# A change to a kernel

A Trainium2 kernel in raw Bass. Each change is traced through the code before it is run; then its result is given, and at the end why.

## The inputs

The reference program's inputs, by name, type and shape:

~~~text
x: float32 [6250, 128]
src: int32 [106250]
dst: int32 [106250]
edge_attr_3: float32 [106250, 3]
edge_attr_64: float32 [106250, 64]
edge_weight: float32 [106250]
L0_gnn_virt_h: float32 [1, 128]
L0_gnn_virt_edge_index: int32 [2, 1]
L0_gnn_Wq: float32 [128, 128]
L0_gnn_bq: float32 [128]
L0_gnn_Wk: float32 [128, 128]
L0_gnn_bk: float32 [128]
L0_gnn_Wv: float32 [128, 128]
L0_gnn_bv: float32 [128]
L1_gnn_W1n: float32 [128, 128]
L1_gnn_b1n: float32 [128]
L1_gnn_W2n: float32 [128, 128]
L1_gnn_b2n: float32 [128]
L1_gnn_W1e: float32 [64, 128]
L1_gnn_b1e: float32 [128]
L1_gnn_W2e: float32 [128, 128]
L1_gnn_b2e: float32 [128]
L1_gnn_gin_eps: float32 []
L1_gnn_rms_w: float32 [128]
L2_gnn_W_up0: float32 [32, 32]
L2_gnn_W_up1: float32 [32, 32]
L2_gnn_mlp_w0: float32 [8, 64]
L2_gnn_mlp_b0: float32 [64]
L2_gnn_mlp_w1: float32 [64, 64]
L2_gnn_mlp_b1: float32 [64]
L2_gnn_mlp_w2: float32 [64, 128]
L2_gnn_mlp_b2: float32 [128]
L2_gnn_W_out0: float32 [64, 32]
L2_gnn_W_out1: float32 [64, 32]
L3_gnn_W_src: float32 [128, 128]
L3_gnn_b_src: float32 [128]
L3_gnn_W_dst: float32 [128, 128]
L3_gnn_b_dst: float32 [128]
L3_gnn_W_v: float32 [128, 128]
L3_gnn_b_v: float32 [128]
~~~

## The kernel

This version passes the check below. Parts that the changes do not touch are left out, as marked.

~~~python
from contextlib import ExitStack
import concourse.bass as bass
from concourse import mybir
P = 128
N_NODES = 6250
N_EDGES = 106250
D = 128
N_TILES = -(-N_NODES // P)
N_CHUNKS = -(-N_EDGES // P)
GROUP = 4
SLOTS = 4
N_GROUPS = -(-(N_CHUNKS + N_TILES - 1) // (GROUP * SLOTS)) * SLOTS
N_ITEMS = GROUP * N_GROUPS
ITEM_TILES = -(-N_ITEMS // P)
ITEMS_PAD = ITEM_TILES * P
BLOCK = 7
N_BLOCKS = N_TILES // BLOCK
assert N_BLOCKS * BLOCK == N_TILES
FULL_TILES = N_NODES // P
REST = N_NODES - FULL_TILES * P
HEADS0, HDIM0 = 8, 16
ED = 64
MUL, NB, RH = 32, 8, 64
SQ3 = 3.0 ** 0.5
AVG = 16.0
FAR = 1 << 20
LOW = -3.0e38
LN_EPS = 1e-5
RMS_EPS = 1.1920929e-07
F32 = mybir.dt.float32
I32 = mybir.dt.int32
ALU = mybir.AluOpType
ACT = mybir.ActivationFunctionType
AX = mybir.AxisListType
DVE_ENGINE = mybir.EngineType.DVE
PE_ENGINE = mybir.EngineType.PE
SP_ENGINE = mybir.EngineType.SP
ds = bass.ds
CLIPPED = "the setup clips tiles and chunks to their tables"
W0 = 128 + HEADS0 + 1
# ... lines 41 to 43 left out
ACC_W = max(W0, W1, W2, W3)
class Counter:
    def __init__(self, sem, by=1):
        self.sem, self.by, self.at, self.per, self.round = sem, by, 0, 0, 0
    def did(self, instruction):
        instruction.then_inc(self.sem, self.by)
        self.at += self.by
        return self, self.at
def wait(engine, *marks):
    last = {}
    for counter, at in marks:
        last[counter] = max(at, last.get(counter, 0))
    for counter, at in last.items():
        engine.wait_ge(counter.sem, counter.round * counter.per + at)
def rounds(nc, counters, engines, n, body, ready):
    for c in counters:
        c.at = c.per = c.round = 0
# ... lines 61 to 63 left out
    with nc.Fori(1, n) as b:
        for c in counters:
            c.round, c.at = b, 0
        for e in engines:
            for c in counters:
                if c.per:
                    e.wait_ge(c.sem, b * c.per)
            e.wait_ge(ready, 1)
        body(b)
    for c in counters:
        assert c.at == c.per
class Phase(ExitStack):
    def __init__(self, nc, tag):
        super().__init__()
        self.nc, self.tag, self.sems = nc, tag, []
    def sb(self, name, shape, dt=F32):
        return self.enter_context(self.nc.sbuf_tensor(f"{self.tag}_{name}", shape, dt))
    def sem(self, name):
        self.sems.append(self.nc.alloc_semaphore(f"{self.tag}_{name}"))
        return self.sems[-1]
    def end(self):
        self.nc.all_engine_barrier()
        self.nc.clear_and_free_semaphores(self.sems)
        self.nc.all_engine_barrier()
class Group:
    def __init__(self, i, slot):
        self.i, self.slot, self.n = i, slot, i * SLOTS + slot
        self.r2 = slot % 2
        self.old = lambda k: not isinstance(self.n, int) or self.n >= k
def pipeline(nc, stages):
    depth = max(lag for lag, _ in stages)
    assert depth <= SLOTS
    def step(i, v):
        for lag, fn in stages:
            u = v - lag
            g = Group(i + u // SLOTS, u % SLOTS)
            if isinstance(g.n, int) and not 0 <= g.n < N_GROUPS:
                continue
            fn(g)
# ... lines 103 to 109 left out
def build(nc, a):
    PE, V, A, G, SP = nc.tensor, nc.vector, nc.scalar, nc.gpsimd, nc.sync
    ENGINES = (PE, V, A, G, SP)
    root = ExitStack()
    def dram(name, shape, dt=F32):
        return nc.dram_tensor(name, shape, dt).ap()
    first_col = dram("dst_heads", [2, ITEMS_PAD], I32)
    item_rows = dram("item_rows", [2, ITEMS_PAD], I32)
    local_d = dram("local_d", [P, ITEMS_PAD])
    local_last_d = dram("local_last_d", [P, ITEMS_PAD])
    src_d = dram("src_d", [P, ITEMS_PAD], I32)
    rhat_d = dram("rhat_d", [P, ITEMS_PAD, 3])
    reset_d = dram("reset_d", [ITEMS_PAD // GROUP, GROUP * P])
    emb_d = dram("emb_d", [ITEMS_PAD // 2, NB, 2, P])
    kv_t = dram("kv_t", [N_TILES * P, 2 * D])
    x1_t = dram("x1_t", [N_TILES * P, D + 1])
    up_t = dram("up_t", [N_TILES * P, D])
    fs_t = dram("fs_t", [N_TILES * P, D])
    fsv_t = dram("fsv_t", [N_TILES * P, 2 * D])
    def by_tile(table):
        return table.rearrange("(t p) d -> p t d", p=P)
    def sb(ctx, name, shape, dt=F32):
        return ctx.enter_context(nc.sbuf_tensor(name, shape, dt))
    x = sb(root, "x", [P, N_TILES, D])
    acc = sb(root, "acc", [P, N_TILES, ACC_W])
    ident = sb(root, "ident", [P, P])
    node_iota = sb(root, "node_iota", [P, P])
    ones_row = sb(root, "ones_row", [1, P])
    tile_of = sb(root, "tile_of", [1, ITEMS_PAD], I32)
    bank = [root.enter_context(nc.psum_tensor(f"bank{i}", [P, 512], F32)) for i in range(8)]
    def counters(ctx):
        return lambda name, by=1: Counter(ctx.sem(name), by)
    def setup():
        with Phase(nc, "set") as ctx:
            make = counters(ctx)
            pe, v, act, g = make("pe"), make("v"), make("act"), make("g")
            dma = lambda name: make(name, 16)
            d_x, d_head, d_items, d_out = dma("d_x"), dma("d_head"), dma("d_items"), dma("d_out")
            d_rows, d_tile = dma("d_rows"), dma("d_tile")
# ... lines 149 to 192 left out
            before = sb(ctx, "before", [P, N_CHUNKS])
            jump = sb(ctx, "jump", [P, N_CHUNKS])
            wait(PE, ident_ready, m0, m)
            for k, (r, lo) in enumerate([(1, 0), (1, 512), (3, 0), (3, 512)]):
                hi = min(lo + 512, N_CHUNKS)
                m = pe.did(PE.matmul(bank[k][:, 0:hi - lo], ones_row[:], row[:, r, lo:hi], start=True, stop=True))
# ... lines 199 to 241 left out
            assert (6 + NB) * ITEMS_PAD <= N_TILES * ACC_W
            reset = sb(ctx, "reset", [P, ITEM_TILES, P])
            tmp = sb(ctx, "tmp", [P, 2, ITEM_TILES, P])
            wait(V, rows_in)
# ... lines 246 to 248 left out
            for q in range(ITEM_TILES):
                m = v.did(V.tensor_scalar(by_item[:, 0, q, :], dst[:, q, 1:P + 1], tile_base[:, q:q + 1], None,
                                          ALU.subtract))
            mb = v.did(V.tensor_tensor(reset[:], dst[:, :, 1:P + 1], dst[:, :, 0:P], ALU.not_equal))
            mc = v.did(V.tensor_tensor(tmp[:, 0], dst[:, :, 1:P + 1], dst[:, :, 2:P + 2], ALU.not_equal))
            wait(V, m, mb, mc)
            m_reset = v.did(V.tensor_scalar(reset[:], reset[:], LOW, None, ALU.mult))
            m = v.did(V.scalar_tensor_tensor(out=tmp[:, 1], in0=by_item[:, 0], scalar=1.0, in1=tmp[:, 0],
                                             op0=ALU.add, op1=ALU.mult))
# ... lines 258 to 276 left out
            wait(SP, m_reset)
            d_out.did(SP.dma_start(reset_d.rearrange("g (i e) -> (g i) e", i=GROUP)
                                   .rearrange("(q p) e -> p q e", p=P), reset[:]))
            table_f = [sb(ctx, f"table{k}", [P, ITEMS_PAD]) for k in range(2)]
            table_src = sb(ctx, "table_src", [P, ITEMS_PAD], I32)
# ... lines 282 to 323 left out
    def node_phase(tag, body, weights=()):
        with Phase(nc, tag) as ctx:
            k = NodePhase(ctx)
            k.load(weights(ctx, k) if weights else [])
            body_fn = body(ctx, k)
            V.memset(k.small[:], 0.0).then_inc(k.ready, 1)
            V.wait_ge(k.ready, 1)
            rounds(nc, k.all, (PE, V, A), N_BLOCKS, body_fn, k.ready)
            for e in ENGINES:
                for c in k.all:
                    e.wait_ge(c.sem, c.per * N_BLOCKS)
            ctx.end()
    class NodePhase:
        def __init__(self, ctx):
            self.ctx, self.sb, self.ready = ctx, ctx.sb, ctx.sem("ready")
            make = counters(ctx)
            self.pe, self.v, self.act = make("pe"), make("v"), make("act")
            self.out = make("out", 16)
            self.w = make("w", 16)
            self.prep = make("prep")
            self.all = [self.pe, self.v, self.act, self.out]
            self.small = ctx.sb("small", [P, 4, BLOCK])
            self.square = ctx.sb("square", [P, BLOCK, D])
        def load(self, pairs):
            for to, of in pairs:
                self.w.did(SP.dma_start(to, of))
            if pairs:
                for e in ENGINES:
                    wait(e, (self.w, self.w.at))
        def prepare(self, engine, instruction):
            wait(engine, self.prep.did(instruction))
        def prepared(self):
            for e in ENGINES:
                wait(e, (self.prep, self.prep.at))
        def then(self, engine, *marks):
            wait(engine, *marks)
            engine.wait_ge(self.ready, 1)
        def transpose(self, of, to, ready, banks):
            wait(PE, *ready)
            done = []
            for n, (lo, hi) in enumerate(((0, 4), (4, BLOCK))):
                for j in range(lo, hi):
                    m = PE.transpose(bank[banks[n]][:, (j - lo) * P:(j - lo + 1) * P], of[:, j, :], ident[:])
                m = self.pe.did(m)
                wait(A, m)
                done.append(self.act.did(A.activation(
                    to[:, lo:hi, :], bank[banks[n]][:, 0:(hi - lo) * P].rearrange("p (t d) -> p t d", d=P),
                    ACT.Copy)))
            return done
        def project(self, pairs, ready, banks):
            wait(PE, *ready)
            out = []
            for n, (lo, hi) in enumerate(((0, 4), (4, BLOCK))):
                for j in range(lo, hi):
                    for k, (xt, w) in enumerate(pairs):
                        m = PE.matmul(bank[banks[n]][:, (j - lo) * P:(j - lo + 1) * P], xt[:, j, :], w,
                                      start=(k == 0), stop=(k == len(pairs) - 1))
                out.append((slice(lo, hi), bank[banks[n]][:, 0:(hi - lo) * P].rearrange("p (t d) -> p t d", d=P),
                            self.pe.did(m)))
            return out
        def moment(self, of, ready, eps, col):
            wait(A, *ready)
            m = self.act.did(A.activation(self.square[:], of, ACT.Square))
            wait(V, m)
# ... lines 388 to 395 left out
            return m
        def layernorm(self, z, to, ready):
            wait(V, *ready)
            m = self.v.did(V.tensor_reduce(self.small[:, 0, :], z, AX.X, ALU.add))
            wait(V, m)
            m = self.v.did(V.tensor_scalar(self.small[:, 0, :], self.small[:, 0, :], 1.0 / D, None, ALU.mult))
            wait(V, m)
            m = self.v.did(V.tensor_tensor(z, z, spread(self.small[:, 0, :]), ALU.subtract))
            m = self.moment(z, [m], LN_EPS, 1)
            wait(V, m)
            return self.v.did(V.tensor_tensor(to, z, spread(self.small[:, 1, :]), ALU.mult))
    def spread(col, width=D):
        return col.unsqueeze(2).to_broadcast([P, col.shape[1], width])
    def tiles_of(row):
        return row.unsqueeze(1).to_broadcast([P, BLOCK, row.shape[1]])
    def vec_row(v):
        return v.rearrange("(a n) -> a n", a=1).to_broadcast([P, v.shape[0]])
    def vec_col(v):
        return v.rearrange("(n a) -> n a", a=1)
    def project0(queries):
        def weights(ctx, k):
            k.wqkv, k.bqkv = k.sb("w3", [P, 3 * D]), k.sb("b3", [P, 3 * D])
            pairs = []
            for n, name in enumerate(("k", "v", "q")):
                pairs.append((k.wqkv[:, n * D:(n + 1) * D], a[f"L0_gnn_W{name}"]))
                pairs.append((k.bqkv[:, n * D:(n + 1) * D], vec_row(a[f"L0_gnn_b{name}"])))
            return pairs
        def make(ctx, k):
            xin, xt, kv = k.sb("xin", [P, BLOCK, D]), k.sb("xt", [P, BLOCK, D]), k.sb("kv", [P, BLOCK, 2 * D])
            def body(b):
                own = ds(b * BLOCK, BLOCK)
                m = k.act.did(A.activation(xin[:], x[:, own, :], ACT.Copy))
                ready = k.transpose(xin, xt, [m], (0, 1))
                done = project3(k, xt, ready, k.wqkv, k.bqkv, kv, queries[:, own, :])
                k.then(SP, *done)
                k.out.did(SP.dma_start(by_tile(kv_t)[:, own, :], kv[:]))
            return body
        node_phase("proj0", make, weights)
    def project3(k, xt, ready, w, bias, first, rest):
        wait(PE, *ready)
        done = []
        for j in range(BLOCK):
            b = 2 + j % 6
            if j >= 6:
                wait(PE, done[2 * (j - 6) + 1])
            m = k.pe.did(PE.matmul(bank[b][:, 0:3 * D], xt[:, j, :], w[:], start=True, stop=True))
            wait(V, m)
            done.append(k.v.did(V.tensor_tensor(first[:, j, :], bank[b][:, 0:2 * D], bias[:, 0:2 * D], ALU.add)))
            done.append(k.v.did(V.tensor_tensor(rest[:, j, :], bank[b][:, 2 * D:3 * D], bias[:, 2 * D:3 * D],
                                                ALU.add)))
        return done
    def after0(inv_root_deg):
        def make(ctx, k):
            z, t1 = k.sb("z", [P, BLOCK, D]), k.sb("t1", [P, BLOCK, D + 1])
            zs = k.sb("zs", [P, 2, BLOCK, HEADS0])
            def body(b):
                own = ds(b * BLOCK, BLOCK)
                m = k.v.did(V.tensor_scalar(zs[:, 0], acc[:, own, D:D + HEADS0], 1e-6, None, ALU.add))
                mb = k.v.did(V.tensor_scalar(k.small[:, 2, :], acc[:, own, D + HEADS0], 1.0, None, ALU.max))
                wait(A, mb)
                ma = k.act.did(A.activation(k.small[:, 3, :], k.small[:, 2, :], ACT.Sqrt))
                wait(V, m, ma)
                m = k.v.did(V.reciprocal(zs[:, 1], zs[:, 0]))
                mr = k.v.did(V.reciprocal(k.small[:, 2, :], k.small[:, 3, :]))
                wait(V, m, mr)
                mi = k.v.did(V.tensor_copy(inv_root_deg[:, own], k.small[:, 2, :]))
                for j in range(BLOCK):
                    m = k.v.did(V.tensor_tensor(
                        z[:, j, :].rearrange("p (h c) -> p h c", h=HEADS0),
                        acc[:, ds(b * BLOCK + j, 1), 0:D].rearrange("p a (h c) -> p (a h) c", h=HEADS0),
                        spread(zs[:, 1, j, :], HDIM0), ALU.mult))
                wait(V, m, mi)
                m = k.v.did(V.tensor_tensor(z[:], z[:], x[:, own, :], ALU.add))
                m = k.layernorm(z[:], x[:, own, :], [m])
                wait(V, m)
                k.v.did(V.tensor_tensor(t1[:, :, 0:D], x[:, own, :], spread(k.small[:, 2, :]), ALU.mult))
                m = k.v.did(V.tensor_copy(t1[:, :, D:D + 1], k.small[:, 2, :].unsqueeze(2)))
                k.then(SP, m)
                k.out.did(SP.dma_start(by_tile(x1_t)[:, own, :], t1[:]))
            return body
        node_phase("after0", make)
    def after1(inv_root_deg):
        def weights(ctx, k):
            k.w2e, k.w1n, k.w2n, k.up = (k.sb(n, [P, D]) for n in ("w2e", "w1n", "w2n", "up"))
            k.b2e, k.b2n, k.rms = (k.sb(n, [P, D]) for n in ("b2e", "b2n", "rms"))
            k.b1n, k.eps = k.sb("b1n", [P, 1]), k.sb("eps", [P, 1])
            k.prepare(G, G.memset(k.up[:], 0.0))
            k.prepared()
            pairs = [(k.w2e[:], a["L1_gnn_W2e"]), (k.w1n[:], a["L1_gnn_W1n"]), (k.w2n[:], a["L1_gnn_W2n"]),
                     (k.b2e[:], vec_row(a["L1_gnn_b2e"])), (k.b2n[:], vec_row(a["L1_gnn_b2n"])),
                     (k.rms[:], vec_row(a["L1_gnn_rms_w"])), (k.b1n[:], vec_col(a["L1_gnn_b1n"])),
                     (k.eps[:], a["gin_eps"].to_broadcast([P, 1])),
                     (k.up[0:MUL, 0:MUL], a["L2_gnn_W_up0"])]
            pairs += [(k.up[MUL + c:P:3, MUL + MUL * c:2 * MUL + MUL * c], a["L2_gnn_W_up1"]) for c in range(3)]
            return pairs
        def make(ctx, k):
# ... lines 492 to 495 left out
            def body(b):
                own = ds(b * BLOCK, BLOCK)
                m = k.act.did(A.activation(h[:], acc[:, own, D + 1:W1], ACT.Copy))
                mx = k.act.did(A.activation(x1[:], x[:, own, :], ACT.Copy))
                mb = k.v.did(V.tensor_copy(k.small[:, 2, :], acc[:, own, D]))
                ready = k.transpose(h, ht, [m], (0, 1))
                wait(V, mb)
                for j in range(BLOCK):
                    m = k.v.did(V.tensor_scalar(z[:, j, :], k.b2e[:], k.small[:, 2, j:j + 1], None, ALU.mult))
                wait(V, m)
                m = k.v.did(V.tensor_tensor(z[:], z[:], acc[:, own, 0:D], ALU.add))
                for part, ps, done in k.project([(ht, k.w2e[:])], ready, (2, 3)):
                    wait(V, m, done)
                    ms = k.v.did(V.tensor_tensor(z[:, part, :], z[:, part, :], ps, ALU.add))
                wait(V, ms)
                m = k.v.did(V.tensor_tensor(z[:], z[:], spread(inv_root_deg[:, own]), ALU.mult))
                wait(V, m, mx)
                m = k.v.did(V.scalar_tensor_tensor(out=h[:], in0=x1[:], scalar=k.eps[:], in1=z[:],
                                                   op0=ALU.mult, op1=ALU.add))
                ready = k.transpose(h, ht, [m], (0, 1))
                wait(PE, *ready)
                hid = []
                for n, (lo, hi) in enumerate(((0, 4), (4, BLOCK))):
                    m = k.pe.did(PE.matmul(bank[4 + n][:, 0:(hi - lo) * P], k.w1n[:],
                                           ht[:, lo:hi, :].rearrange("p t d -> p (t d)"), start=True, stop=True))
                    wait(A, m)
                    hid.append(k.act.did(A.activation(h[:, lo:hi, :].rearrange("p t d -> p (t d)"),
                                                      bank[4 + n][:, 0:(hi - lo) * P], ACT.Relu, bias=k.b1n[:])))
                m = None
                for part, ps, done in k.project([(h, k.w2n[:])], hid, (2, 3)):
                    wait(V, done)
                    ms = k.v.did(V.tensor_tensor(z[:, part, :], ps, x1[:, part, :], ALU.add))
                wait(V, ms)
                m = k.v.did(V.tensor_tensor(z[:], z[:], tiles_of(k.b2n[:]), ALU.add))
                m = k.moment(z[:], [m], RMS_EPS, 2)
                wait(V, m)
                m = k.v.did(V.tensor_tensor(z[:], z[:], spread(k.small[:, 2, :]), ALU.mult))
                wait(V, m)
                m = k.v.did(V.tensor_tensor(z[:], z[:], tiles_of(k.rms[:]), ALU.mult))
                wait(V, m)
                m = k.v.did(V.tensor_tensor(z[:], z[:], x1[:], ALU.add))
                m = k.layernorm(z[:], h[:], [m])
                k.then(A, m)
                mx = k.act.did(A.activation(x[:, own, :], h[:], ACT.Copy))
                ready = k.transpose(h, ht, [m], (0, 1))
                out = []
                for part, ps, done in k.project([(ht, k.up[:])], ready, (2, 3)):
                    wait(V, done)
                    out.append(k.v.did(V.tensor_copy(t2[:, part, :], ps)))
                k.then(SP, *out)
                k.out.did(SP.dma_start(by_tile(up_t)[:, own, :], t2[:]))
            return body
        node_phase("after1", make, weights)
    def after2(at_dst):
        def weights(ctx, k):
            k.raw = k.sb("raw", [P, 2, MUL])
            k.wo = k.sb("wo", [P, 2, D])
            k.w3, k.b3 = k.sb("w3", [P, 3 * D]), k.sb("b3", [P, 3 * D])
            k.prepare(G, G.memset(k.wo[:], 0.0))
            k.prepare(G, G.memset(k.raw[:], 0.0))
            k.prepared()
            pairs = [(k.raw[0:2 * MUL, 0, :], a["L2_gnn_W_out0"]), (k.raw[2 * MUL:P, 0, :], a["L2_gnn_W_out1"]),
                     (k.raw[0:2 * MUL, 1, :], a["L2_gnn_W_out1"]), (k.raw[2 * MUL:P, 1, :], a["L2_gnn_W_out1"])]
            for n, name in enumerate(("src", "v", "dst")):
                pairs.append((k.w3[:, n * D:(n + 1) * D], a[f"W_{name}_t"]))
                pairs.append((k.b3[:, n * D:(n + 1) * D], vec_row(a[f"L3_gnn_b_{name}"])))
            return pairs
        def make(ctx, k):
            scale = (2 * MUL) ** -0.5 / AVG
            k.prepare(V, V.tensor_scalar(k.wo[0:2 * MUL, 0, 0:MUL], k.raw[0:2 * MUL, 0, :], scale, None, ALU.mult))
            for c, (lo, half) in enumerate(((2 * MUL, 0), (0, 1), (2 * MUL, 1))):
                for row, factor in ((lo, scale * SQ3), (lo + MUL, scale)):
                    k.prepare(V, V.tensor_scalar(k.wo[row:row + MUL, half, MUL + c:P:3],
                                                 k.raw[row:row + MUL, half, :], factor, None, ALU.mult))
            k.prepared()
            h, ht, ht2, z, xt = (k.sb(n, [P, BLOCK, D]) for n in ("h", "ht", "ht2", "z", "xt"))
            t3 = k.sb("t3", [P, BLOCK, 2 * D])
            def body(b):
                own = ds(b * BLOCK, BLOCK)
                m = k.act.did(A.activation(h[:], acc[:, own, 0:D], ACT.Copy))
                mb = k.act.did(A.activation(z[:], acc[:, own, D:2 * D], ACT.Copy))
                ready = k.transpose(h, ht, [m], (0, 1)) + k.transpose(z, ht2, [mb], (2, 3))
                for part, ps, done in k.project([(ht, k.wo[:, 0, :]), (ht2, k.wo[:, 1, :])], ready, (4, 5)):
                    wait(V, done)
                    m = k.v.did(V.tensor_tensor(z[:, part, :], ps, x[:, ds(b * BLOCK + part.start,
                                                                         part.stop - part.start), :], ALU.add))
                m = k.layernorm(z[:], h[:], [m])
                k.then(A, m)
                k.act.did(A.activation(x[:, own, :], h[:], ACT.Copy))
                ready = k.transpose(h, xt, [m], (0, 1))
                done = project3(k, xt, ready, k.w3, k.b3, t3, at_dst[:, own, 0:D])
                k.then(SP, *done)
                k.out.did(SP.dma_start(by_tile(fsv_t)[:, own, :], t3[:]))
                k.out.did(SP.dma_start(by_tile(fs_t)[:, own, :], t3[:, :, 0:D]))
            return body
        node_phase("after2", make, weights)
    def maxima(at_dst):
        def make(ctx, k):
            s, r = k.sb("s", [P, BLOCK, D]), k.sb("r", [P, BLOCK, D])
            def body(b):
                own = ds(b * BLOCK, BLOCK)
                m = k.v.did(V.tensor_tensor(s[:], acc[:, own, 0:D], at_dst[:, own, 0:D], ALU.add))
                wait(A, m)
                m = k.act.did(A.activation(r[:], s[:], ACT.Relu, scale=0.8))
                wait(V, m)
                k.v.did(V.scalar_tensor_tensor(out=at_dst[:, own, D:2 * D], in0=s[:], scalar=0.2, in1=r[:],
                                               op0=ALU.mult, op1=ALU.add))
            return body
        node_phase("maxima", make)
    def after3():
        def make(ctx, k):
            z, s, y = (k.sb(n, [P, BLOCK, D]) for n in ("z", "s", "y"))
            def body(b):
                own = ds(b * BLOCK, BLOCK)
                m = k.v.did(V.tensor_scalar(s[:], acc[:, own, D:2 * D], 1e-30, None, ALU.max))
                wait(V, m)
                m = k.v.did(V.reciprocal(z[:], s[:]))
                wait(V, m)
                m = k.v.did(V.tensor_tensor(z[:], z[:], acc[:, own, 0:D], ALU.mult))
                wait(V, m)
                m = k.v.did(V.tensor_tensor(z[:], z[:], x[:, own, :], ALU.add))
                m = k.layernorm(z[:], y[:], [m])
                k.then(A, m)
                k.act.did(A.activation(x[:, own, :], y[:], ACT.Copy))
            return body
        node_phase("after3", make)
        with nc.semaphore("written") as written:
            SP.dma_start(a["out"][0:FULL_TILES * P, :].rearrange("(t p) d -> p t d", p=P),
                         x[:, 0:FULL_TILES, :]).then_inc(written, 16)
            SP.dma_start(a["out"][FULL_TILES * P:N_NODES, :], x[0:REST, FULL_TILES, :]).then_inc(written, 16)
            SP.wait_ge(written, 32)
    class EdgePass:
        def __init__(self, ctx, table, width, sums, local, fixed=()):
            self.ctx, self.sb, self.sem, self.table, self.sums = ctx, ctx.sb, ctx.sem, table, sums
            self.src = self.sb("src", [P, N_ITEMS], I32)
            self.local = self.sb("local", [P, N_ITEMS])
            self.index = self.sb("index", [P, SLOTS, GROUP], I32)
            self.rows = self.sb("rows", [P, SLOTS, GROUP, width])
            self.sel = self.sb("sel", [P, SLOTS, GROUP, P])
            self.s_index = [self.sem(f"index{u}") for u in range(SLOTS)]
            self.s_rows = [self.sem(f"rows{u}") for u in range(SLOTS)]
            self.s_sel = self.sem("sel")
            self.s_sums = self.sem("sums")
            self.s_added = self.sem("added")
            self.s_load = self.sem("load")
            self.loads = 0
            self.zeroed = self.sem("zeroed")
            self.load([(self.src[:], src_d[:, 0:N_ITEMS]), (self.local[:], local[:, 0:N_ITEMS])] + list(fixed))
            G.memset(acc[:, :, 0:sums], 0.0).then_inc(self.zeroed, 1)
            V.wait_ge(self.zeroed, 1)
        def load(self, pairs):
            for to, of in pairs:
                SP.dma_start(to, of).then_inc(self.s_load, 16)
                self.loads += 16
            for e in ENGINES:
                e.wait_ge(self.s_load, self.loads)
        def loaded(self, engine):
            engine.wait_ge(self.s_load, self.loads)
        def gather(self, g, s_free, per=1):
            u = g.slot
            if g.old(SLOTS):
                SP.wait_ge(self.s_rows[u], g.i * 64)
                self.loaded(SP)
            SP.dma_start(self.index[:, u, :], self.src[:, ds(g.n * GROUP, GROUP)]).then_inc(self.s_index[u], 16)
            G.wait_ge(self.s_index[u], (g.i + 1) * 16)
            if g.old(SLOTS):
                G.wait_ge(s_free, (g.n - (SLOTS - 1)) * per)
            self.loaded(G)
            for i in range(GROUP):
                G.indirect_dma_start(out=self.rows[:, u, i, :], out_offset=None, in_=self.table,
                                     in_offset=bass.IndirectOffsetOnAxis(ap=self.index[:, u, i:i + 1], axis=0)
                                     ).then_inc(self.s_rows[u], 16)
        def have_rows(self, engine, g):
            engine.wait_ge(self.s_rows[g.slot], (g.i + 1) * 64)
        def select(self, g):
            if g.old(SLOTS):
                V.wait_ge(self.s_sums, (g.n - (SLOTS - 1)) * GROUP)
            for i in range(GROUP):
                m = V.tensor_scalar(self.sel[:, g.slot, i, :], node_iota[:],
                                    self.local[:, ds(g.n * GROUP + i, 1)], None, ALU.is_equal)
            m.then_inc(self.s_sel, 1)
        def scatter(self, g, parts):
            for i in range(GROUP):
                if g.old(1):
                    PE.wait_ge(self.s_added, (g.n - 1) * GROUP + i + 1)
                for at, rows in parts(i):
                    m = PE.matmul(bank[i][:, at:at + rows.shape[1]], self.sel[:, g.slot, i, :], rows,
                                  start=True, stop=True)
                m.then_inc(self.s_sums, 1)
        def add(self, g):
            tiles = self.tiles(g, DVE_ENGINE)
            for i in range(GROUP):
                V.wait_ge(self.s_sums, g.n * GROUP + i + 1)
                if i or g.old(1):
                    V.wait_ge(self.s_added, g.n * GROUP + i)
                to = acc[:, ds(tiles[i], 1), 0:self.sums]
                V.tensor_tensor(to, to, bank[i][:, 0:self.sums].unsqueeze(1), ALU.add).then_inc(self.s_added, 1)
        def tiles(self, g, engine):
            _, tiles = nc.values_load_multi_w_load_instructions(
                tile_of[0:1, ds(g.n * GROUP, GROUP)], engines=(engine,), min_val=0, max_val=N_TILES - 1,
                skip_runtime_bounds_check_because=CLIPPED)
            return tiles
        def run(self, stages):
            pipeline(nc, stages)
            for e in ENGINES:
                e.wait_ge(self.s_added, N_ITEMS)
            self.ctx.end()
    class Turned:
        def __init__(self, ps, n_bank):
            self.ps, self.bank = ps, n_bank
            self.sel_t = ps.sb("sel_t", [P, 2, GROUP, P])
            self.s_t = ps.sem("t")
            self.s_copied = ps.sem("copied")
        def turn(self, g, s_used):
            PE.wait_ge(self.ps.s_sel, g.n + 1)
            if g.old(1):
                PE.wait_ge(self.s_copied, g.n)
            for i in range(GROUP):
                m = PE.transpose(bank[self.bank][:, i * P:(i + 1) * P], self.ps.sel[:, g.slot, i, :], ident[:])
            m.then_inc(self.s_t, 1)
            A.wait_ge(self.s_t, g.n + 1)
            if g.old(2):
                A.wait_ge(s_used, g.n - 1)
            A.activation(self.sel_t[:, g.r2].rearrange("p i e -> p (i e)"), bank[self.bank][:], ACT.Copy
                         ).then_inc(self.s_copied, 1)
    def quad(b, width=P):
        return bank[b][:, 0:GROUP * width].rearrange("p (i d) -> p i d", i=GROUP)
    def edges0(queries):
        with Phase(nc, "e0") as ctx:
            ps = EdgePass(ctx, kv_t, 2 * D, W0, local_d)
            turned = Turned(ps, 4)
            B_Q, B_S = 5, 6
# ... lines 728 to 737 left out
            def gather(g):
                ps.gather(g, s_msg)
            def front(g):
                ps.select(g)
                turned.turn(g, s_q)
            def scores(g):
# ... lines 744 to 747 left out
                for i in range(GROUP):
                    m = PE.matmul(bank[B_Q][:, i * P:(i + 1) * P], turned.sel_t[:, g.r2, i, :],
                                  queries[:, ds(tiles[i], 1), :].rearrange("p a d -> p (a d)"),
                                  start=True, stop=True)
                m.then_inc(s_q, 1)
                ps.have_rows(V, g)
                V.wait_ge(s_q, g.n + 1)
                if g.old(1):
                    V.wait_ge(s_dots, g.n)
                V.tensor_tensor(prod[:], ps.rows[:, g.slot, :, 0:D], quad(B_Q), ALU.mult).then_inc(s_prod, 1)
                V.wait_ge(s_prod, g.n + 1)
                if g.old(1):
# ... lines 760 to 774 left out
            def sums(g):
                PE.wait_ge(s_msg, g.n + 1)
                ps.scatter(g, lambda i: [(0, msg[:, g.r2, i, :])])
                ps.add(g)
            def message(g):
                V.wait_ge(s_score, 2 * (g.n + 1))
                for i in range(GROUP):
                    m = V.tensor_tensor(msg[:, g.r2, i, 0:D].rearrange("p (h c) -> p h c", c=HDIM0),
                                        ps.rows[:, g.slot, i, D:2 * D].rearrange("p (h c) -> p h c", c=HDIM0),
                                        spread(score[:, i * HEADS0:(i + 1) * HEADS0], HDIM0), ALU.mult)
                m.then_inc(s_msg, 1)
            ps.run([(0, gather), (0, front), (1, scores), (2, sums), (1, message)])
    def edges1():
        with Phase(nc, "e1") as ctx:
            w1 = ctx.sb("w1", [ED + 1, D])
            chunk_of = ctx.sb("chunk", [1, ITEMS_PAD], I32)
            ps = EdgePass(ctx, x1_t, D + 1, W1, local_d,
                          [(w1[0:ED, :], a["L1_gnn_W1e"]),
                           (w1[ED:ED + 1, :], a["L1_gnn_b1e"].rearrange("(a n) -> a n", a=1)),
                           (chunk_of[:], item_rows[1:2, :])])
            attr = ps.sb("attr", [ED + 1, SLOTS, GROUP, P])
            hid = ps.sb("hid", [P, 2, GROUP, D])
            s_attr = [ps.sem(f"attr{u}") for u in range(SLOTS)]
            s_h, s_relu, ones = ps.sem("h"), ps.sem("relu"), ps.sem("ones")
            B_H = (4, 5)
            V.memset(attr[ED:ED + 1, :, :, :], 1.0).then_inc(ones, 1)
            PE.wait_ge(ones, 1)
            def gather(g):
                ps.gather(g, ps.s_sums, GROUP)
                u = g.slot
                if g.old(SLOTS):
                    SP.wait_ge(s_h, g.n - (SLOTS - 1))
                ps.loaded(SP)
                _, chunks = nc.values_load_multi_w_load_instructions(
                    chunk_of[0:1, ds(g.n * GROUP, GROUP)], engines=(SP_ENGINE,), min_val=0, max_val=N_CHUNKS - 1,
                    skip_runtime_bounds_check_because=CLIPPED)
                for i in range(GROUP):
                    SP.dma_start(attr[0:ED, u, i, :], a["attr_rows"][ds(chunks[i], 1), :, :]
                                 .rearrange("a k e -> (a k) e")).then_inc(s_attr[u], 16)
            def hidden(g):
                ps.select(g)
                PE.wait_ge(s_attr[g.slot], (g.i + 1) * 64)
                if g.old(2):
                    PE.wait_ge(s_relu, (g.n - 1) * GROUP)
                for i in range(GROUP):
                    m = PE.matmul(bank[B_H[g.r2]][:, i * P:(i + 1) * P], attr[:, g.slot, i, :], w1[:],
                                  start=True, stop=True)
                m.then_inc(s_h, 1)
                A.wait_ge(s_h, g.n + 1)
                ps.have_rows(A, g)
                if g.old(2):
                    A.wait_ge(ps.s_sums, (g.n - 1) * GROUP)
                for i in range(GROUP):
                    A.activation(hid[:, g.r2, i, :], bank[B_H[g.r2]][:, i * P:(i + 1) * P], ACT.Relu,
                                 scale=ps.rows[:, g.slot, i, D:D + 1]).then_inc(s_relu, 1)
            def sums(g):
                PE.wait_ge(s_relu, (g.n + 1) * GROUP)
                PE.wait_ge(ps.s_sel, g.n + 1)
                ps.have_rows(PE, g)
                ps.scatter(g, lambda i: [(0, ps.rows[:, g.slot, i, :]), (D + 1, hid[:, g.r2, i, :])])
                ps.add(g)
            ps.run([(0, gather), (0, hidden), (1, sums)])
    def edges2():
        with Phase(nc, "e2") as ctx:
# ... lines 839 to 856 left out
            h1 = ps.sb("h1", [2 * RH, 2, 2 * P])
            h2 = ps.sb("h2", [RH + 1, 2, 4 * P])
            w1ss = ps.sb("w1ss", [P, GROUP, MUL])
            u_c = ps.sb("u_c", [P, GROUP, 3, MUL])
            u = ps.sb("u", [P, GROUP, MUL])
            msg = ps.sb("msg", [P, 2, GROUP, W2])
            s_emb = [ps.sem(f"emb{n}") for n in range(SLOTS)]
            s_h1, s_silu1, s_h2, s_silu2, s_w, s_dir = (ps.sem(n) for n in
                                                        ("h1", "silu1", "h2", "silu2", "w", "dir"))
            s_w1ss, s_u_c, s_u, s_msg, ones = (ps.sem(n) for n in ("w1ss", "u_c", "u", "msg", "ones"))
            B_H1, B_H2, B_W, B_DIR = 4, 5, 6, 7
            V.memset(h2[RH:RH + 1, :, :], 1.0).then_inc(ones, 1)
            PE.wait_ge(ones, 1)
            def gather(g):
                ps.gather(g, s_msg)
                if g.old(SLOTS):
                    SP.wait_ge(s_h1, g.n - (SLOTS - 1))
                    ps.loaded(SP)
                SP.dma_start(emb[:, g.slot, :],
                             emb_d[ds(g.n * 2, 2), :, :, :].rearrange("a j b e -> (a j) (b e)")
                             ).then_inc(s_emb[g.slot], 16)
            def hidden1(g):
                PE.wait_ge(s_emb[g.slot], (g.i + 1) * 16)
                if g.old(1):
                    PE.wait_ge(s_silu1, g.n)
                PE.matmul(bank[B_H1][:, 0:2 * P], w0[:], emb[:, g.slot, :], start=True, stop=True
                          ).then_inc(s_h1, 1)
                A.wait_ge(s_h1, g.n + 1)
                if g.old(2):
                    A.wait_ge(s_h2, g.n - 1)
                A.activation(h1[:, g.r2, :], bank[B_H1][:, 0:2 * P], ACT.Silu, bias=b0[:]).then_inc(s_silu1, 1)
            def hidden2(g):
                PE.wait_ge(s_silu1, g.n + 1)
                if g.old(1):
                    PE.wait_ge(s_silu2, g.n)
                for h in range(2):
                    m = PE.matmul(bank[B_H2][0:RH, h * 2 * P:(h + 1) * 2 * P], w1[:, h, :], h1[:, g.r2, :], start=True, stop=True)
                m.then_inc(s_h2, 1)
                A.wait_ge(s_h2, g.n + 1)
                if g.old(2):
                    A.wait_ge(s_w, g.n - 1)
                A.activation(h2[0:RH, g.r2, :], bank[B_H2][0:RH, :], ACT.Silu, bias=b1[:]).then_inc(s_silu2, 1)
            def messages(g):
# ... lines 900 to 908 left out
                to = msg[:, g.r2]
                rows = ps.rows[:, g.slot]
                ss, vv = rows[:, :, 0:MUL], rows[:, :, MUL:].rearrange("p i (c k) -> p i c k", c=3)
                turned_to = to[:, :, 2 * MUL:].rearrange("p i (c s k) -> p i c s k", c=3, s=2)
                direction = bank[B_DIR][:, 0:GROUP * 3].rearrange("p (i c) -> p i c", c=3).unsqueeze(3) \
                    .to_broadcast([P, GROUP, 3, MUL])
                def thrice(t):
                    return t.unsqueeze(2).to_broadcast([P, GROUP, 3, MUL])
                if g.old(1):
                    V.wait_ge(s_msg, g.n)
                V.tensor_scalar(bank[B_DIR][:, 0:GROUP * 3], rhat[:, ds(g.n * GROUP, GROUP), :]
                                .rearrange("p i c -> p (i c)"), 1.0, None, ALU.mult).then_inc(s_dir, 1)
                ps.have_rows(V, g)
# ... lines 922 to 935 left out
            def sums(g):
                PE.wait_ge(s_msg, g.n + 1)
                PE.wait_ge(ps.s_sel, g.n + 1)
                ps.scatter(g, lambda i: [(0, msg[:, g.r2, i, :])])
                ps.add(g)
            ps.run([(0, gather), (3, sums), (0, hidden1), (1, hidden2), (2, messages)])
    def edges3_max():
        with Phase(nc, "e3m") as ctx:
            ps = EdgePass(ctx, fs_t, D, D, local_last_d)
            reset = ps.sb("reset", [P, SLOTS, GROUP * P])
            run = ps.sb("run", [P, 2, GROUP * P])
            back = ps.sb("back", [P, 2, GROUP, P])
            s_reset = [ps.sem(f"reset{u}") for u in range(SLOTS)]
            s_f, s_run, s_b, s_back, start = (ps.sem(n) for n in ("f", "run", "b", "back", "start"))
            B_F, B_B = (4, 5), (6, 7)
            V.memset(run[:], LOW).then_inc(start, 1)
            V.wait_ge(start, 1)
            def gather(g):
                ps.gather(g, s_f)
                if g.old(SLOTS):
                    SP.wait_ge(s_run, g.n - (SLOTS - 1))
                    ps.loaded(SP)
                SP.dma_start(reset[:, g.slot, :], reset_d[ds(g.n, 1), :].to_broadcast([P, GROUP * P])
                             ).then_inc(s_reset[g.slot], 16)
            def forward(g):
                ps.have_rows(PE, g)
                if g.old(2):
                    PE.wait_ge(s_run, g.n - 1)
                for i in range(GROUP):
                    m = PE.transpose(bank[B_F[g.r2]][:, i * P:(i + 1) * P], ps.rows[:, g.slot, i, :], ident[:])
                m.then_inc(s_f, 1)
                ps.select(g)
                V.wait_ge(s_f, g.n + 1)
                V.wait_ge(s_reset[g.slot], (g.i + 1) * 16)
                if g.old(1):
                    V.wait_ge(s_run, g.n)
                if g.old(2):
                    V.wait_ge(s_b, g.n - 1)
                V.tensor_tensor_scan(run[:, g.r2, :], reset[:, g.slot, :], bank[B_F[g.r2]][:],
                                     run[:, 1 - g.r2, GROUP * P - 1:GROUP * P], ALU.add, ALU.max
                                     ).then_inc(s_run, 1)
# ... lines 977 to 989 left out
            def sums(g):
                PE.wait_ge(s_back, g.n + 1)
                PE.wait_ge(ps.s_sel, g.n + 1)
                ps.scatter(g, lambda i: [(0, back[:, g.r2, i, :])])
                ps.add(g)
            ps.run([(0, gather), (0, forward), (1, backward), (2, sums)])
    def edges3(at_dst):
        with Phase(nc, "e3") as ctx:
            ps = EdgePass(ctx, fsv_t, 2 * D, W3, local_d)
            turned = Turned(ps, 4)
            B_A, B_M, B_E = 5, 6, 7
# ... lines 1001 to 1005 left out
            def gather(g):
                if g.old(SLOTS):
                    G.wait_ge(s_a, g.n - (SLOTS - 1))
                ps.gather(g, s_msg)
            def front(g):
                ps.select(g)
                turned.turn(g, s_a)
            def scores(g):
# ... lines 1014 to 1018 left out
                for i in range(GROUP):
                    dst_rows = at_dst[:, ds(tiles[i], 1), :].rearrange("p a d -> p (a d)")
                    cols = slice(i * P, (i + 1) * P)
                    PE.matmul(bank[B_A][:, cols], ident[:], ps.rows[:, g.slot, i, 0:D], start=True, stop=False)
                    PE.matmul(bank[B_A][:, cols], turned.sel_t[:, g.r2, i, :], dst_rows[:, 0:D],
                              start=False, stop=True)
# ... lines 1025 to 1045 left out
            def sums(g):
                PE.wait_ge(s_msg, g.n + 1)
                ps.scatter(g, lambda i: [(0, msg[:, g.r2, i, :])])
                ps.add(g)
            def message(g):
                V.wait_ge(s_exp, 2 * (g.n + 1))
                V.tensor_tensor(msg[:, g.r2, :, 0:D], ps.rows[:, g.slot, :, D:2 * D], quad(B_E), ALU.mult
                                ).then_inc(s_msg, 1)
            ps.run([(0, gather), (0, front), (1, scores), (2, sums), (1, message)])
    with root:
        setup()
        with nc.sbuf_tensor("queries", [P, N_TILES, D], F32) as queries:
            project0(queries)
            edges0(queries)
        with nc.sbuf_tensor("inv_root_deg", [P, N_TILES], F32) as inv_root_deg:
# ... lines 1061 to 1064 left out
        with nc.sbuf_tensor("at_dst", [P, N_TILES, 2 * D], F32) as at_dst:
# ... lines 1066 to 1070 left out
_WEIGHTS = ["L0_gnn_Wq", "L0_gnn_bq", "L0_gnn_Wk", "L0_gnn_bk", "L0_gnn_Wv", "L0_gnn_bv",
# ... lines 1072 to 1075 left out
def kernel(**inputs):
# ... lines 1077 to 1082 left out
    def chunks(v, fill):
        v = np.concatenate([v, np.full((pad,) + v.shape[1:], fill, v.dtype)])
        return v.reshape((N_CHUNKS, P) + v.shape[1:])
# ... lines 1086 to 1101 left out
    aps = {name: nc.dram_tensor(f"in_{name}", v.shape, _mybir.dt.from_np(v.dtype), kind="ExternalInput").ap()
           for name, v in arrays.items()}
    aps["out"] = nc.dram_tensor("out_x", (N_NODES, D), F32, kind="ExternalOutput").ap()
# ... lines 1105 to 1108 left out
~~~

## The check

Each version is built for the chip and then run in the instruction-level simulator with its race detector on. The run must end, and the outputs must be finite and agree with the reference within bounds. A version can fail by a data race, a semaphore race, a deadlock, NaN or inf, wrong values, a read of memory that it has not written, or a refusal by the build. The simulator fills memory that was never written with NaN and refuses most reads of bytes that still belong to an earlier tile.

## Change 1, to the kernel above

~~~diff
--- before.py
+++ after.py
@@ -128,6 +128,9 @@
     fsv_t = dram("fsv_t", [N_TILES * P, 2 * D])
     def by_tile(table):
         return table.rearrange("(t p) d -> p t d", p=P)
+    carrier = {e: e.alloc_register(f"carrier{n}") for n, e in enumerate((G, A))}
+    def carry(engine):
+        engine.reg_alu(carrier[engine], carrier[engine], 0, ALU.mult)
     def sb(ctx, name, shape, dt=F32):
         return ctx.enter_context(nc.sbuf_tensor(name, shape, dt))
     x = sb(root, "x", [P, N_TILES, D])
@@ -355,9 +358,6 @@
         def prepared(self):
             for e in ENGINES:
                 wait(e, (self.prep, self.prep.at))
-        def then(self, engine, *marks):
-            wait(engine, *marks)
-            engine.wait_ge(self.ready, 1)
         def transpose(self, of, to, ready, banks):
             wait(PE, *ready)
             done = []
@@ -427,7 +427,7 @@
                 m = k.act.did(A.activation(xin[:], x[:, own, :], ACT.Copy))
                 ready = k.transpose(xin, xt, [m], (0, 1))
                 done = project3(k, xt, ready, k.wqkv, k.bqkv, kv, queries[:, own, :])
-                k.then(SP, *done)
+                wait(SP, *done)
                 k.out.did(SP.dma_start(by_tile(kv_t)[:, own, :], kv[:]))
             return body
         node_phase("proj0", make, weights)
@@ -470,7 +470,7 @@
                 wait(V, m)
                 k.v.did(V.tensor_tensor(t1[:, :, 0:D], x[:, own, :], spread(k.small[:, 2, :]), ALU.mult))
                 m = k.v.did(V.tensor_copy(t1[:, :, D:D + 1], k.small[:, 2, :].unsqueeze(2)))
-                k.then(SP, m)
+                wait(SP, m)
                 k.out.did(SP.dma_start(by_tile(x1_t)[:, own, :], t1[:]))
             return body
         node_phase("after0", make)
@@ -535,14 +535,15 @@
                 wait(V, m)
                 m = k.v.did(V.tensor_tensor(z[:], z[:], x1[:], ALU.add))
                 m = k.layernorm(z[:], h[:], [m])
-                k.then(A, m)
+                wait(A, m)
+                carry(A)
                 mx = k.act.did(A.activation(x[:, own, :], h[:], ACT.Copy))
                 ready = k.transpose(h, ht, [m], (0, 1))
                 out = []
                 for part, ps, done in k.project([(ht, k.up[:])], ready, (2, 3)):
                     wait(V, done)
                     out.append(k.v.did(V.tensor_copy(t2[:, part, :], ps)))
-                k.then(SP, *out)
+                wait(SP, *out)
                 k.out.did(SP.dma_start(by_tile(up_t)[:, own, :], t2[:]))
             return body
         node_phase("after1", make, weights)
@@ -580,11 +581,12 @@
                     m = k.v.did(V.tensor_tensor(z[:, part, :], ps, x[:, ds(b * BLOCK + part.start,
                                                                          part.stop - part.start), :], ALU.add))
                 m = k.layernorm(z[:], h[:], [m])
-                k.then(A, m)
+                wait(A, m)
+                carry(A)
                 k.act.did(A.activation(x[:, own, :], h[:], ACT.Copy))
                 ready = k.transpose(h, xt, [m], (0, 1))
                 done = project3(k, xt, ready, k.w3, k.b3, t3, at_dst[:, own, 0:D])
-                k.then(SP, *done)
+                wait(SP, *done)
                 k.out.did(SP.dma_start(by_tile(fsv_t)[:, own, :], t3[:]))
                 k.out.did(SP.dma_start(by_tile(fs_t)[:, own, :], t3[:, :, 0:D]))
             return body
@@ -615,7 +617,8 @@
                 wait(V, m)
                 m = k.v.did(V.tensor_tensor(z[:], z[:], x[:, own, :], ALU.add))
                 m = k.layernorm(z[:], y[:], [m])
-                k.then(A, m)
+                wait(A, m)
+                carry(A)
                 k.act.did(A.activation(x[:, own, :], y[:], ACT.Copy))
             return body
         node_phase("after3", make)
@@ -649,18 +652,15 @@
                 self.loads += 16
             for e in ENGINES:
                 e.wait_ge(self.s_load, self.loads)
-        def loaded(self, engine):
-            engine.wait_ge(self.s_load, self.loads)
         def gather(self, g, s_free, per=1):
             u = g.slot
             if g.old(SLOTS):
                 SP.wait_ge(self.s_rows[u], g.i * 64)
-                self.loaded(SP)
             SP.dma_start(self.index[:, u, :], self.src[:, ds(g.n * GROUP, GROUP)]).then_inc(self.s_index[u], 16)
             G.wait_ge(self.s_index[u], (g.i + 1) * 16)
             if g.old(SLOTS):
                 G.wait_ge(s_free, (g.n - (SLOTS - 1)) * per)
-            self.loaded(G)
+            carry(G)
             for i in range(GROUP):
                 G.indirect_dma_start(out=self.rows[:, u, i, :], out_offset=None, in_=self.table,
                                      in_offset=bass.IndirectOffsetOnAxis(ap=self.index[:, u, i:i + 1], axis=0)
@@ -802,12 +802,11 @@
             def gather(g):
                 ps.gather(g, ps.s_sums, GROUP)
                 u = g.slot
-                if g.old(SLOTS):
-                    SP.wait_ge(s_h, g.n - (SLOTS - 1))
-                ps.loaded(SP)
                 _, chunks = nc.values_load_multi_w_load_instructions(
                     chunk_of[0:1, ds(g.n * GROUP, GROUP)], engines=(SP_ENGINE,), min_val=0, max_val=N_CHUNKS - 1,
                     skip_runtime_bounds_check_because=CLIPPED)
+                if g.old(SLOTS):
+                    SP.wait_ge(s_h, g.n - (SLOTS - 1))
                 for i in range(GROUP):
                     SP.dma_start(attr[0:ED, u, i, :], a["attr_rows"][ds(chunks[i], 1), :, :]
                                  .rearrange("a k e -> (a k) e")).then_inc(s_attr[u], 16)
@@ -871,7 +870,6 @@
                 ps.gather(g, s_msg)
                 if g.old(SLOTS):
                     SP.wait_ge(s_h1, g.n - (SLOTS - 1))
-                    ps.loaded(SP)
                 SP.dma_start(emb[:, g.slot, :],
                              emb_d[ds(g.n * 2, 2), :, :, :].rearrange("a j b e -> (a j) (b e)")
                              ).then_inc(s_emb[g.slot], 16)
@@ -954,7 +952,6 @@
                 ps.gather(g, s_f)
                 if g.old(SLOTS):
                     SP.wait_ge(s_run, g.n - (SLOTS - 1))
-                    ps.loaded(SP)
                 SP.dma_start(reset[:, g.slot, :], reset_d[ds(g.n, 1), :].to_broadcast([P, GROUP * P])
                              ).then_inc(s_reset[g.slot], 16)
             def forward(g):
~~~

### Trace

1. The diff, in order.
 - Near `by_tile`: new `carrier`, one register for G and one for A, and `carry(engine)`, a `reg_alu` of the register with 0 under `ALU.mult`.
 - `NodePhase.then` is deleted. It waited on its marks and then on `self.ready` at 1.
 - `project0`, `after0`: `k.then(SP, ...)` becomes `wait(SP, ...)` before the stores of `kv` and `t1`.
 - `after1`, `after2`: A gets `wait` plus `carry(A)` before writing `x[:, own, :]`, and SP gets `wait` before storing `t2` or `t3`.
 - `after3`: A gets `wait` plus `carry(A)`.
 - `EdgePass.loaded` is deleted. `gather` loses it on SP, and G has `carry(G)` in its place.
 - `edges1.gather`: the SP wait on `s_h` moves below the register load of `chunks`; `loaded` goes.
 - `edges2.gather`, `edges3_max.gather`: `loaded` goes on SP before the `emb` and `reset` loads.
 No shape, buffer, PSUM bank, increment or wait threshold is altered.

2. Removed waits on `ready`. Does any removed wait supply an order? In `node_phase`, `V.memset(k.small[:], 0.0).then_inc(k.ready, 1)` is the single printed increment, so `ready` goes 0 to 1 before the rounds and stays there. The loop form in `rounds` also has `e.wait_ge(ready, 1)` for PE, V and A at each trip. SP is not in that tuple. SP's stores read `kv`, `t1`, `t2` or `t3`, not `small`. For `kv`, SP still waits for all fourteen marks of `project3`: `wait` reduces them to the maximum, and V's last increment comes last. V's increments ride on its engine instructions, so the count stands for completed writes. The SP need is met without `ready`.

3. SP in `after0`: `wait(SP, m)` names the mark of the last `tensor_copy` into column D of `t1`. The preceding `tensor_tensor` into columns 0 to D increments the same counter first. V's queue is strict FIFO and the mark is cumulative, one per V instruction, so reaching it needs the earlier increment too. The next trip's overwrite of `t1` is held by `e.wait_ge(c.sem, b * c.per)` over `k.all`, which includes `out`. At trip 1 that is `1 * 16`; at the last trip, with `N_TILES = 49` and 7 blocks, it is `6 * 16`. One store completes per trip, so the full 16 has landed each time.

4. SP in `after2` issues two stores: `per` is 32, and the following trip waits for `32 * b`, so both have landed before `t3` is rewritten. `after1` stores once from `t2` after both parts: `wait(SP, *out)` takes the second V mark. That place closes on the count.

5. ACT in `after1`: `wait(A, m)`, `carry(A)`, then `x[:, own, :]` from `h`. The mark is the final multiply of `layernorm` into `h`, so the read follows the write. Could a register operation slip between wait and activation and break the order? It touches neither memory nor a semaphore, and the sequencer processes its stream in order, so the activation cannot be dispatched ahead of the wait. The write to `x` overwrites bytes read by `mx` at the top of the trip; V passed `wait(V, m, mx)` before producing this `m`. `after2` reads `x` on V as the addend before `layernorm`, and `after3` does likewise. All these reads precede the mark.

6. The carrier register: who writes it before its first read? No printed line initialises it, and `carry` reads it as its own source. The product with 0 is 0 whatever an integer register held, and no address, wait threshold or operand uses it afterwards. Whether the builder or simulator objects to the first read is not shown, and the Trainium skill does not say. The only keys are G and A, and the calls are `carry(A)` three times and `carry(G)` once, so no lookup misses. The dictionary comprehension uses `G` and `A` bound two lines into `build`, before it. Two registers are a small addition.

7. `EdgePass.gather`, first trips. For n = 0 to 3, slots 0 to 3 are new: there are no reuse waits. SP loads `index[:, u, :]` from `self.src`. Was `src` loaded? The constructor's `self.load` makes every engine wait for `s_load` at `self.loads`, 32 or more, before `gather` runs. A later `loaded` call repeats a met threshold, since nothing printed clears `s_load` before `end`. G waits `s_index[u] >= 16`, then issues four gathers, raising `s_rows[u]` to 64.

8. A reuse trip, n = 4, slot 0, i = 1: SP waits `s_rows[0] >= 64`, the full count of four gathers, so their reads of `index[:, 0, :]` are finished before the new index DMA. G waits `s_index[0] >= 32`. With `s_free = s_msg`, it waits for `(4 - 3) * 1 = 1`, the message of group 0 that used slot 0. In `edges1`, `s_sums` at `1 * 4` covers group 0's four scatters; ACT's read of the row scale is covered too, because PE first waits `s_relu >= 4`. For n = 20, i = 5, the SP threshold is 320 and the G threshold for messages is 17. For the last: `N_CHUNKS = 831`, so `N_GROUPS = 55 * 4 = 220`, and n = 219, slot 3, i = 54 waits 3456 and 216. Exactly 54 earlier uses give 3456.

9. Moved wait in `edges1`. Does the earlier load of `chunks` read or overwrite live bytes? It reads `chunk_of`, loaded in the constructor and waited on by all engines. It writes SP registers; the preceding group's DMA instructions are already past on the same instruction stream. The attribute writes still follow `SP.wait_ge(s_h, g.n - (SLOTS - 1))`. For n = 4 that is 1: group 0's last hidden matmul, and the matmuls finish in program order. For n = 219 it is 216. No writer of `attr` moved above its guard.

10. Could the moved wait form a cycle? The register load needs only `chunk_of`. `s_h` for group n - 3 - 1 needs attributes and relus of older groups, none of which waits for group n. The index DMA remains ahead of the `s_h` wait as it was. No cycle arises.

11. `edges2`: at n = 4, `s_h1 >= 1` guards `emb` slot 0. `edges3_max`: `s_run >= 1` guards `reset` slot 0, whose reader is the scan. Both guards stay, and their DMAs follow directly. The dynamic source of each is `ds(g.n * 2, 2)` or `ds(g.n, 1)`. A register-threshold wait now stands directly before a register-addressed DMA on SP, a neighbourhood the earlier version separated with a constant wait. Is that refused? V already has such a pair: `wait(V, m, mx)` style waits precede `inv_root_deg[:, own]` and `x[:, own, :]` operands. For a DMA, waits are taken by the issuing sequencer. The builder's treatment is not printed, so a residual build risk remains.

12. Left-out lines in edges0, edges2, edges3 and others could still name `then` or `loaded`; every printed use is converted, and nothing printed shows a leftover.

13. Weighing: no ordering is lost, since every removed wait repeats a threshold that was permanently met or unneeded. The riskiest access is the reuse of `attr`, closed by `SP.wait_ge(s_h, g.n - (SLOTS - 1))` still preceding the four DMAs. The remaining danger is a refusal around the uninitialised carrier or the wait beside a dynamic DMA. The forecast is a pass.

Verdict before the run: it passes the check (chance of passing: 75 in 100).

### Result

The version passed the check.

## Why change 1 passed

A near version deadlocked:

~~~text
DeadlockException: Deadlock detected!
simulate(): machine quiescent with 20 timeline(s) still parked — deadlock:
  core 0 I-8023: parked on SemWait { wait: SyncWait { sync_type: semaphore, id: 113, ant_name: Some("e3m_reset0"), wait_mode: sem_ge_imm, wait_value: Some(16), wait_reg: None }, receive_overhead_ns: 7 }
  core 0 I-8053: parked on SemWait { wait: SyncWait { sync_type: semaphore, id: 118, ant_name: Some("e3m_run"), wait_mode: sem_ge_imm, wait_value: Some(1), wait_reg: None }, receive_overhead_ns: 29 }
[cut]
~~~

From that version to this one:

~~~diff
--- before.py
+++ after.py
@@ -953,5 +953,5 @@
                 if g.old(SLOTS):
                     SP.wait_ge(s_run, g.n - (SLOTS - 1))
-                    SP.dma_start(reset[:, g.slot, :], reset_d[ds(g.n, 1), :].to_broadcast([P, GROUP * P])
+                SP.dma_start(reset[:, g.slot, :], reset_d[ds(g.n, 1), :].to_broadcast([P, GROUP * P])
                              ).then_inc(s_reset[g.slot], 16)
             def forward(g):
~~~

Every removed wait repeats a threshold already reached. `EdgePass.load` made all engines wait for `s_load`, and `ready` rises once, at the memset before the rounds. The guards that protect reused buffers stay.

An easy place to break is `edges3_max.gather`, where (as in `edges2.gather` above its `emb` load) deleting `ps.loaded(SP)` leaves a one-line `if g.old(SLOTS):` directly above the `reset` load. The load must run for every group. For n = 0 to 3, `g.old(SLOTS)` is false, so only the wait may be skipped. Here `SP.dma_start(reset[:, g.slot, :], ...)` stands outside the `if`, and group 0 raises `s_reset[0]` to 16 before V's `V.wait_ge(s_reset[g.slot], (g.i + 1) * 16)`.

The near version had the load inside the `if`. The first load of slot 0 was then group 4's, behind `SP.wait_ge(s_run, g.n - (SLOTS - 1))`, a wait for 1. That first `s_run` increment comes from group 0's scan, which waits for `e3m_reset0` at 16. The message shows I-8023 parked on `e3m_reset0` at 16, likely V before group 0's scan, and I-8053 on `e3m_run` at 1, an instruction that needs that scan. The message names no engine: SP's wait for group 4 has this threshold, but so does PE's in `forward` for n = 2, and `backward` is left out, so the lines printed do not show that I-8053 is SP.

The rule comes from the code: each wait whose threshold is not already reached needs increments that reach it and do not depend on it.

The trace in hindsight. The forecast was right. Steps 2, 7 and 8 decided it: the removed waits were already met and the slot-reuse guards remain. Recounted: 831 chunks, 220 groups, the last at i = 54 with thresholds 3456 and 216. Step 11 tested `reset` only at n = 4 and did not say that its load also runs for n = 0 to 3, which is the point the near version broke; step 7 followed only the index load there. The result settles for this build and simulator the doubts of steps 6 and 11, the uninitialised carrier and the register-threshold wait beside a dynamic DMA, and step 12's worry about leftover names in unseen lines. Behaviour on the chip is not run.

To carry over. When a line is deleted from a conditional block that guards slot reuse, check that the load after it still runs for the first SLOTS groups, and that its semaphore reaches the first consumer's threshold without needing that consumer.
